# A change to a kernel

A Trainium2 kernel in raw Bass. Each change is traced through the code before it is run; then its result is given, and at the end why.

## The inputs

From the reference program:

~~~python
kernel_name = 'mk_conv_seq_d2_conv_nhwc768_r4_295d19'
~~~

The reference program's inputs, by name, type and shape:

~~~text
x: float32 [1, 48, 48, 192]
L0_conv_qkv_w: float32 [192, 576]
L0_conv_qkv_b: float32 [576]
L0_conv_proj_w: float32 [192, 192]
L0_conv_proj_b: float32 [192]
L0_conv_rel_pos_h: float32 [95, 16]
L0_conv_rel_pos_w: float32 [95, 16]
L0_conv_ln1_g: float32 [192]
L0_conv_ln1_b: float32 [192]
L0_conv_ln2_g: float32 [192]
L0_conv_ln2_b: float32 [192]
L0_conv_mlp_w1: float32 [192, 768]
L0_conv_mlp_b1: float32 [768]
L0_conv_mlp_w2: float32 [768, 192]
L0_conv_mlp_b2: float32 [192]
L1_conv_g1: float32 [192]
L1_conv_be1: float32 [192]
L1_conv_g2: float32 [192]
L1_conv_be2: float32 [192]
L1_conv_w1: float32 [8, 24, 24, 2]
L1_conv_b1: float32 [8, 24, 2]
L1_conv_w2: float32 [8, 24, 24, 2]
L1_conv_b2: float32 [8, 24, 2]
L1_conv_fc1_w: float32 [192, 768]
L1_conv_fc1_b: float32 [768]
L1_conv_fc2_w: float32 [768, 192]
L1_conv_fc2_b: float32 [192]
~~~

## The kernel

This version passes the check below. Parts that the changes do not touch are left out, as marked.

~~~python
from contextlib import ExitStack
import concourse.bass as bass
from concourse import mybir
F32 = mybir.dt.float32
F16 = mybir.dt.float16
ALU = mybir.AluOpType
ACT = mybir.ActivationFunctionType
AX = mybir.AxisListType.X
ds = bass.ds
S = 48
N = S * S
C = 192
C2 = C // 2
NH = 12
HD = C // NH
SCALE = HD ** -0.5
T = 96
NT = N // T
CT = 4
NC = NT // CT
CW = CT * T
HID = 4 * C
HM = HID // 128
KT = N // 128
QW = 2 * CW
NQ = N // QW
STEPS = NQ * KT
GS = STEPS // NQ
MP = 5
MW = 464
GT = KT // NQ
GU = GT * MP
LEAD = 15
H3 = 3
OR = 6
OT = S // OR
# ... lines 37 to 40 left out
NV = 9
QR = 3 * HD + 4 * R3
# ... lines 43 to 47 left out
def chunks(body):
    for c in range(NC):
        body(c, c + 1 < NC)
# ... lines 51 to 53 left out
def norm_chunk(dve, nc, src, stats, mv, rstd, dst, sem, n, dst_free, beside_root=lambda: None):
    dve.nop(nofuse=True)
    for t in range(CT):
        ins = nc.vector.bn_stats(stats[:, t, :], src[:, t, :])
# ... lines 58 to 68 left out
    for t in range(CT):
        ins = nc.vector.tensor_scalar(dst[:, t, :], src[:, t, :], mv[:, t, 0:1], rstd[:, 1, t:t + 1],
# ... lines 71 to 75 left out
def build(nc, d, out):
    ctx = ExitStack()
    with ctx:
        def sb(name, shape, dt=F32, where=ctx):
            return where.enter_context(nc.sbuf_tensor(name, shape, dt))
# ... lines 81 to 84 left out
        kq_d = nc.dram_tensor("kq_d", (2, 2, C, N), F16).ap()
        qw_d = nc.dram_tensor("qw_d", (2, C, N), F16).ap()
        rel_d = nc.dram_tensor("rel_d", (2, NH, S, 2, N), F16).ap()
        m_d = nc.dram_tensor("m_d", (2, QW), F16).ap()
        u1_d = nc.dram_tensor("u1_d", (S, 2, KF, C), F32).ap()
        x3_d = nc.dram_tensor("x3_d", (N, C), F32).ap()
        u2_d = nc.dram_tensor("u2_d", (S, 2, KF, C), F32).ap()
        with ExitStack() as r:
            khl = sb("khl", [C2, 2, 4, 2, CW], F16, r)
        with ExitStack() as r:
# ... lines 95 to 100 left out
        w_up = [sb("w_up0", [C2, 2, 2, HID], F16)]
        w_dn = [sb("w_dn0", [128, 2, HM, C], F16)]
# ... lines 103 to 116 left out
        with ExitStack() as r:
            qc0, kc0 = (sb(n, [128, N], F16, r) for n in ("qc0", "kc0"))
# ... lines 119 to 123 left out
        khlw = sb("khlw", [C2, 2, 2, 2, CW], F16)
        mx_p = sb("mx_p", [128, KT, MP])
        mx = sb("mx", [128, KT])
        mneg = sb("mneg", [GT, 128], F16)
        rden = sb("rden", [T, 2 * CT])
        half_of = sb("half_of", [2 * S, 2])
        with ExitStack() as r:
            rel = [sb(f"rel{i}", [2 * S, S, S], F32, r) for i in range(2)]
            rel_hi = [sb(f"rel_hi{i}", [2 * S, S, S], F16, r) for i in range(2)]
            xnt = [sb(f"xnt{i}", [C2 + 1, 2, CW], F32, r) for i in range(2)]
            xnk = [sb(f"xnk{i}", [C2 + 1, 2, CW], F32, r) for i in range(2)]
            xin2 = [xin, sb("xin1", [T, CT, C], F32, r)]
        with ExitStack() as r:
            stage = [[sb(f"stage_{part}{i}", [2 * S, H3, N], F16, r) for part in ("hi", "lo")] for i in range(2)]
        with ExitStack() as r:
            x1 = sb("x1", [T, NT, C], F32, r)
            xnt_all = sb("xnt_all", [C2, NC, 2, 2, CW], F16, r)
            r3 = sb("r3", [T, NT, C], F32, r)
        ka = sb("ka", [128, 2, N], F16)
        qv = sb("qv", [128, 2, NV, QW], F16)
        qc1, kc1 = (sb(n, [128, N], F16) for n in ("qc1", "kc1"))
        qc, kc = (qc0, qc1), (kc0, kc1)
        spare = sb("spare", [128, 2 * N], F16)
        with ExitStack() as r:
# ... lines 148 to 154 stand in the diff
            o_sb = sb("o_sb", [128, 2, CW], F32, r)
            w_up_f = [sb(f"w_up_f{i}", [C2, 2, HID], F32, r) for i in range(2)]
            w_dn_f = [sb(f"w_dn_f{i}", [128, HM, C], F32, r) for i in range(2)]
        with ExitStack() as r:
            hid_f = sb("hid_f", [128, HM, CW], F32, r)
        f_x = sb("f_x", [C2, 2, KG, 2, S])
        f_a = sb("f_a", [C2, 2, KG, 2, S])
        f_r = sb("f_r", [C2, 2, KG, 2, S])
        f_y = sb("f_y", [2 * S, KG, C])
        f_c = sb("f_c", [2 * S, KG, C])
        f_o = sb("f_o", [2 * S, KG, C])
        f_u = sb("f_u", [2 * S, KG, C])
        h1 = sb("h1", [T, CT, C])
        hid = sb("hid", [128, HM, 2, CW], F16)
        u_sb = sb("u_sb", [4 * KF, CT, C])
        w_up.append(sb("w_up1", [C2, 2, 2, HID], F16))
        w_dn.append(sb("w_dn1", [128, 2, HM, C], F16))
        xnt_f = sb("xnt_f", [C2, 2, CW])
        y_sb = sb("y_sb", [T, CT, C])
        f_in = sb("f_in", [2 * S, 2, KG, C])
        at_t = sb("at_t", [C2 + 1, 2, CW])
# ... lines 176 to 203 left out
        k_out = [sem("k_out0"), sem("k_out1")]
# ... lines 205 to 207 left out
        qh_in = [sem(f"qh_in{i}") for i in range(NC // 2)]
# ... lines 209 to 211 left out
        op_lo = sem("op_lo")
        q_out = [sem("q_out0"), sem("q_out1")]
        q_first = sem("q_first")
        q_rest = sem("q_rest")
        onehot_k_in = [sem("onehot_k_in0"), sem("onehot_k_in1")]
        onehot_c_in = [sem("onehot_c_in0"), sem("onehot_c_in1")]
        c_in = [sem("c_in0"), sem("c_in1")]
        k_in = [sem("k_in0"), sem("k_in1")]
        qv_in = [sem("qv_in0"), sem("qv_in1")]
# ... lines 221 to 223 left out
        at_one = sem("at_one")
        v_in = sem("v_in")
        unit_ps = sem("unit_ps")
        unit_ok = sem("unit_ok")
        mx_red = sem("mx_red")
        m_out = sem("m_out")
# ... lines 230 to 279 left out
        def load(eng, dst, src):
            eng.dma_start(dst, src, allow_slow_non_contiguous=True).then_inc(consts, 16)
            NCONST[0] += 16
        def load_weights(eng):
# ... lines 284 to 291 left out
            for i, nm in enumerate(("L0_conv_mlp_b2", "L1_conv_g1", "L1_conv_be1", "L1_conv_fc2_b")):
                load(eng, rows[:, i, :], d[nm].rearrange("(o c) -> o c", o=1).to_broadcast([128, C]))
        def load_transforms(eng):
# ... lines 295 to 298 left out
            for r in range(2):
                load(eng, f_b2[r * S:(r + 1) * S, :], d["f_b2"][r:r + 1, :].to_broadcast([S, C]))
# ... lines 301 to 309 left out
        assert GU * 6 == 2 * GS * 5
        GROUP_K = LEAD % 5 + 5
        ROW_STORES = 16 * 4
        def units(first, last):
            at = {x: [] for x in range(2 * STEPS)}
            for x in range(2 * STEPS):
                k = x // 6 * 5 + x % 6 + LEAD
                if x % 6 < 5:
                    if not (last and k // GU >= NQ - 1):
                        at[x].append(("max", k // GU + 1, k % GU))
                elif k % GU == GROUP_K and not (last and k // GU >= NQ):
                    at[x].append(("mt", k // GU, 0))
            for q in range(NQ):
                if not (first and q == 0):
                    at[2 * q * GS + 11].append(("out", q - 1, 0))
            return at
        def chunk_of(x, c):
            return x[:, ds(c, 1), :, :, :].rearrange("p o k l t -> p (o k) l t")
        def is_at(n, head):
            return isinstance(n, int) and n == head
        def units_of(n):
            return units(is_at(n, 0), is_at(n, NH - 1))
# ... lines 332 to 338 stand in the diff
        def units_before(n):
            return len(before) + (0 if is_at(n, 0) else n * U_HEAD - 1)
        def units_to(n, kind, group):
            return units_before(n) + [u[:2] for u in flat(n)].index((kind, group)) + 1
        FREE_BANK = 2
        M_STEP = 13
        def ring_slot(n, p, u):
            if is_at(n, NH - 1) and flat(n)[u][:2] == ("out", 1):
                return FREE_BANK
            return (len(before) + (0 if is_at(n, 0) else p * U_HEAD - 1) + u) % RING
        def s4(p, s):
            return (p * STEPS + s) % 4
        RING = 3
        assert U_HEAD % RING == 0 and MW * (MP - 1) < N <= MW * MP <= 512 * MP
        POOL_TILES = 4
# ... lines 354 to 368 stand in the diff
            def load_x(c):
                wait_used(sp, ln1["out"], c - 1)
                sp.dma_start(xin2[c % 2][:, :, :], x_t[:, c * CT:(c + 1) * CT, :]).then_inc(x_in[c % 2], 16)
            def load_q96(k, c2):
                cols = slice(2 * c2 * CW, 2 * (c2 + 1) * CW)
                for r, part in enumerate((0, 1, 0)):
                    src = (kq_d[1, part], qw_d[part])[k][:, cols].rearrange("(x m) t -> m x t", m=2 * HD)
                    dst = q96[k][2 * HD * r:2 * HD * (r + 1), :, :, cols].rearrange("p g i t -> p (g i) t")
                    sp.dma_start(dst, src).then_inc(qw_in if k else qh_in[c2], 16)
            def load_q_rows(c2):
                for c in (2 * c2, 2 * c2 + 1):
                    sp.wait_ge(q_rows_out[c % 2], 32 * (c // 2 + 1))
                load_q96(0, c2)
            def load_q_columns(c2):
                for c in (2 * c2, 2 * c2 + 1):
                    sp.wait_ge(kqw_out[c % 2], 32 * (c // 2 + 1))
                load_q96(1, c2)
            def first(dst, src):
                sp.dma_start(dst, src, allow_slow_non_contiguous=True).then_inc(first_in, 16)
            def load_table(i):
                table = (d["c_rel_h"], d["c_rel_w"])[i]
                sp.dma_start(rel[i][:, :, :].rearrange("p x y -> p (x y)"),
                             table[0:HD].rearrange("c x y -> c (x y)").unsqueeze(0)
                             .to_broadcast([6, HD, S * S])).then_inc(rel_in[i], 16)
# ... lines 393 to 400 left out
            sp.dma_start(mask[:, :], d["c_mask"][0:2 * HD, :].unsqueeze(0).to_broadcast([3, 2 * HD, 3]))\
              .then_inc(mask_in, 16)
            for c in range(NC):
                if c + 3 < NC:
# ... lines 405 to 408 left out
                for i in (2, 3, 0, 1):
                    dst = kq_d[i // 2, :, (i % 2) * C2:(i % 2 + 1) * C2, c * CW:(c + 1) * CW]
                    sp.dma_start(dst.rearrange("l p t -> p l t"), khl[:, c % 2, i, :, :])\
                      .then_inc((k_out if i < 2 else q_rows_out)[c % 2], 16)
# ... lines 413 to 415 left out
                for i in range(2):
                    dst = qw_d[:, i * C2:(i + 1) * C2, c * CW:(c + 1) * CW]
                    sp.dma_start(dst.rearrange("l p t -> p l t"), khlw[:, c % 2, i, :, :]).then_inc(kqw_out[c % 2], 16)
                if c in (2, 4):
                    load_q_columns(c // 2 - 1)
            load_q_rows(NC // 2 - 1)
            load_q_columns(NC // 2 - 1)
            sp.dma_start(sel[:, :, :], d["c_sel"]).then_inc(sel_in, 16)
            def load_c(n, p, step=None):
                parts = [(qc[p][0:HD, :], kq_d[1, 0:1, ds(n * HD, HD), :]),
                         (kc[p][0:HD, :], kq_d[0, 0:1, ds(n * HD, HD), :])]
                for ab in range(2):
                    parts.append((qc[p][HD + ab * S:HD + (ab + 1) * S, :], rel_d[ab, ds(n, 1), :, 0, :]))
                for i, (dst, src) in enumerate(parts):
                    if step is not None:
                        sp.wait_ge(s_ps, step + i)
                    sp.dma_start(dst, src.rearrange("o p t -> (o p) t")).then_inc(c_in[p], 16)
            def load_k(n, p, step=None):
                for r, part in enumerate((0, 0, 1)):
                    if step is not None:
                        sp.wait_ge(s_ps, step + r)
                    sp.dma_start(ka[r * HD:(r + 1) * HD, p, :],
                                 kq_d[0, part:part + 1, ds(n * HD, HD), :].rearrange("o p t -> (o p) t"))\
                      .then_inc(k_in[p], 16)
            def load_qv(n, q, b, step=None):
                def rows(ab, i):
                    return rel_d[ab, ds(n, 1), i * R3:(i + 1) * R3, :, q * QW:(q + 1) * QW]\
                        .rearrange("o r h t -> (r h) o t").to_broadcast([2 * R3, 3, QW])
                v3 = qv[:, b, :, :].rearrange("p (i j) t -> p i j t", j=3)
                parts = [(qv[r * HD:(r + 1) * HD, b, :, :],
                          kq_d[1, part:part + 1, ds(n * HD, HD), q * QW:(q + 1) * QW]
                          .rearrange("o p t -> p o t").to_broadcast([HD, NV, QW]))
                         for r, part in enumerate((0, 1, 0))]
                for i in range(3):
                    r = 3 * HD
                    parts.append((v3[r:r + 2 * R3, i, :, :], rows(0, i)))
                    r += 2 * R3
                    parts.append((v3[r:r + 2 * R3, :, i, :], rows(1, i)))
                for i, (dst, src) in enumerate(parts):
                    if step is not None:
                        wait_used(sp, s_ps, step + i)
                    sp.dma_start(dst, src).then_inc(qv_in[b], 16)
            def m_through_dram(n, p, q, count):
                b = (p + q) % 2
                sp.wait_ge(unit_ok, count)
                sp.dma_start(m_d[b].rearrange("(k t) -> k t", t=128), mneg[:, :]).then_inc(m_out, 16)
                sp.wait_ge(m_out, 16 * (n * NQ + q + 1))
                sp.dma_start(qv[QR:QR + 1, b, :, :],
                             m_d[b:b + 1, :].unsqueeze(1).to_broadcast([1, NV, QW])).then_inc(qv_in[b], 16)
            def period(n, p):
                last = is_at(n, NH - 1)
                for q in range(1, NQ):
                    step = n * STEPS + (q - 1) * GS
                    load_qv(n, q, (p + q) % 2, step)
                    m_through_dram(n, p, q, units_to(n, "mt", q))
                    if q == 1 and not last:
                        load_k(n + 1, 1 - p, step + M_STEP)
                    if q == 2 and not last and not is_at(n, NH - 2):
                        load_c(n + 2, p, step + M_STEP)
                    if is_at(n, 0):
                        load_mlp(q - 1, step + M_STEP + 3)
                    if is_at(n, 1) and q == 1:
                        load_weights(sp)
                    if is_at(n, 1) and q == 2:
                        load_transforms(sp)
                    if is_at(n, 2):
                        load_filters(sp, q - 1)
                if last:
                    return
                load_qv(n + 1, 0, 1 - p, n * STEPS + (NQ - 1) * GS)
                m_through_dram(n + 1, 1 - p, 0, units_to(n, "mt", NQ))
            def store_rel(s, cols=slice(0, N), i0=0, i1=H3, done=None):
                first_head = 2 * H3 * (s // 2)
# ... lines 489 to 495 stand in the diff
                for k in range(2):
                    for h in range(2):
                        r = 3 * HD + 2 * R3 * k + h
# ... lines 499 to 531 stand in the diff
                sp.wait_ge(s_ps, step)
                sp.dma_start(w_up_f[i][:, :, :], d[up].rearrange("(k p) n -> p k n", p=C2)).then_inc(w_mlp_in, 16)
                sp.wait_ge(s_ps, step + 2)
                sp.dma_start(w_dn_f[i][:, :, :], d[dn].rearrange("(k p) n -> p k n", p=128)).then_inc(w_mlp_in, 16)
            def two_periods(i):
                period(2 * i, 0)
                period(2 * i + 1, 1)
            for i in range(NH // 2 - 1):
                two_periods(i)
            period(NH - 2, 0)
            period(NH - 1, 1)
            def load_xr(c):
                wait_used(sp, x1_ok, c)
                sp.dma_start(xin[:, :, :], x_t[:, ds(c * CT, CT), :]).then_inc(xr_in, 16)
            u1_t = u1_d.rearrange("(t a) r k c -> (a r k) t c", a=2)
            u2_t = u2_d.rearrange("(t a) r k c -> (a r k) t c", a=2)
            def store_u1(c):
                sp.wait_ge(u_ok, c + 1)
                sp.dma_start(u1_t[:, ds(c * CT, CT), :], u_sb[:, :, :]).then_inc(u_out, 16)
            def block0(c, more):
# ... lines 552 to 557 left out
            store_u1(NC - 1)
            sp.wait_ge(u_out, 16 * NC)
# ... lines 560 to 600 left out
            store_out(NC - 1)
            sp.wait_ge(y_out, 16 * NC)
        @block.gpsimd
        def _(pool):
# ... lines 605 to 614 left out
                for i in range(2):
                    pool.wait_ge(kq_lo, 4 * c + 3 + i)
                    nc.gpsimd.tensor_copy(khlw[:, c % 2, i, :, :].rearrange("p l (w h) -> p l w h", w=S),
                                          khl[:, c % 2, 2 + i, :, :].rearrange("p l (h w) -> p l w h", w=S))\
                      .then_inc(qw_ok, 1)
            norm_root(pool, nc, rstd, ln1, 0)
            norm_root(pool, nc, rstd, ln1, 1)
            pool.wait_ge(mask_in, 16)
            pool.wait_ge(ln1["rstd"], 2)
            nc.gpsimd.memset(mask[4 * HD:6 * HD, 2:3], -1.0).then_inc(halves, 1)
            pool.wait_ge(halves, 1)
            nc.gpsimd.tensor_copy(half_of[:, 1:2], mask[:, 0:1])
            nc.gpsimd.tensor_scalar(half_of[:, 0:1], mask[:, 0:1], -1.0, 1.0, ALU.mult, ALU.add).then_inc(halves, 1)
            for c in range(NC):
                if c + 2 < NC:
                    norm_root(pool, nc, rstd, ln1, c + 2)
                columns_first(c)
            pool.wait_ge(op_ps, 4 * OT)
            pool.wait_ge(q_first, 32)
            pool.wait_ge(q_rest, 32)
# ... lines 635 to 648 stand in the diff
            pool.wait_ge(w_scaled, 4)
            for i in range(2):
                for f, hi in ((w_up_f[i], w_up[i][:, :, 0, :]), (w_dn_f[i], w_dn[i][:, 0, :, :])):
                    nc.gpsimd.tensor_copy(hi, f[:, :, :]).then_inc(w_hi, 1)
            pool.wait_ge(w_hi, 4)
            for i in range(2):
                for f, hi, lo in ((w_up_f[i], w_up[i][:, :, 0, :], w_up[i][:, :, 1, :]),
                                  (w_dn_f[i], w_dn[i][:, 0, :, :], w_dn[i][:, 1, :, :])):
                    nc.gpsimd.tensor_tensor(lo, f[:, :, :], hi, ALU.subtract).then_inc(w_pair, 1)
            for i in range(1, NH // 2):
                for p in range(2):
                    pool.wait_ge(pv_ps, (2 * i + p - 1) * PAIRS)
                    copy_v(2 * i + p, p)
            wait_consts(pool)
            def lo_of_hidden(c, sems, tiles=range(HM)):
                for m in tiles:
                    pool.wait_ge(sems["hi"], c * HM + m + 1)
                    nc.gpsimd.tensor_tensor(hid[:, m, 1, :], hid_f[:, m, :], hid[:, m, 0, :],
                                            ALU.subtract).then_inc(sems["lo"], 1)
            def bias_into(c, row, norm, done):
                pool.wait_ge(norm["out"], c + 1)
                x1_c = x1[:, ds(c * CT, CT), :]
                nc.gpsimd.tensor_tensor(x1_c, x1_c, rows[0:T, row:row + 1, :].to_broadcast([T, CT, C]),
                                        ALU.add).then_inc(done, 1)
# ... lines 673 to 687 left out
            skip(NC - 1)
            def bias_into_wide(c):
                pool.wait_ge(x3t_in[c % 2], 16 * (c // 2 + 1))
                x = x3t[:, c % 2, :, :]
                nc.gpsimd.tensor_tensor(x, x, rows[:, 3:4, :].to_broadcast([128, 3, C]), ALU.add).then_inc(x3b_ok, 1)
# ... lines 693 to 700 left out
        def _(act):
# ... lines 702 to 708 left out
                return x.rearrange("p (j a b) -> p a j b", j=3, b=R3)
            def gain_bias(c):
                act.wait_ge(t1_ps, c + 1)
                wait_used(act, v_ps, c - 1)
                for k in range(2):
                    nc.scalar.activation(xnt[c % 2][0:C2, k, :], ps[0:C2, k, 0:CW], ACT.Identity,
                                         bias=shift[0][:, k:k + 1], scale=gain[0][:, k:k + 1])
                    nc.scalar.activation(in_key_order(xnk[c % 2][0:C2, k, :]),
                                         ps[0:C2, k, 0:CW].rearrange("p (a j b) -> p a j b", j=3, b=R3),
                                         ACT.Identity, bias=shift[0][:, k:k + 1],
                                         scale=gain[0][:, k:k + 1]).then_inc(xnt_ok, 1)
            gain_bias(0)
            def table_hi(i):
                act.wait_ge(rel_in[i], 16)
                nc.scalar.activation(rel_hi[i][:, :, :], rel[i][:, :, :], ACT.Copy).then_inc(rel_h16, 1)
            def table(i, e):
                act.wait_ge(rel_pair, i + 1)
                act.wait_ge(halves, 2)
                nc.scalar.activation(stat[i][:, :, e * S:(e + 1) * S], rel_hi[i][:, :, :], ACT.Copy,
                                     scale=half_of[:, e:e + 1]).then_inc(stat_done, 1)
# ... lines 729 to 737 stand in the diff
                wait_used(act, qw_ok, 2 * (c - 1))
                for i in range(4):
                    act.wait_ge(kq_ps, 4 * c + i + 1)
# ... lines 741 to 751 stand in the diff
                act.wait_ge(at_ps, c + 1)
                wait_used(act, pr_ps, c)
                nc.scalar.activation(at_t[0:C2, :, :], ps[0:C2, bank:bank + 2, 0:CW], ACT.Copy).then_inc(att_ok, 1)
            def norm_transposed(c, i, ps_sem, done, bank=4):
                act.wait_ge(ps_sem, c + 1)
                wait_used(act, x_lo, c + i * NC)
                for k in range(2):
                    nc.scalar.activation(xnt_f[:, k, :], ps[0:C2, bank + k, 0:CW], ACT.Identity,
                                         bias=shift[1 + i][:, k:k + 1], scale=gain[1 + i][:, k:k + 1])\
                      .then_inc(done, 1)
                act.wait_ge(done, 2 * c + 2)
                nc.scalar.activation(chunk_of(xnt_all, c)[:, :, 0, :], xnt_f[:, :, :], ACT.Copy).then_inc(x_hi, 1)
            def period(n, p):
                for s in range(STEPS):
                    act.wait_ge(s_ps, n * STEPS + s + 1)
                    if not (is_at(n, 0) and s < 4):
                        act.wait_ge(pv_ps, n * PAIRS + (s - 4) // 2 + 1)
                    nc.scalar.activation(prob[:, s4(p, s), :].rearrange("p (a b) -> p a b", a=2),
                                         ps[:, 3 + 2 * (s % 2):5 + 2 * (s % 2), 0:CW],
                                         ACT.Exp).then_inc(p_ok, 1)
# ... lines 772 to 828 left out
            spectrum(NC - 1)
# ... lines 830 to 863 left out
        def _(pe):
# ... lines 865 to 874 left out
            def transposes(src, bank):
                for k in range(2):
                    for t in range(CT):
                        ins = nc.tensor.transpose(ps[0:C2, bank + k, t * T:(t + 1) * T],
                                                  src[:, t, k * C2:(k + 1) * C2], ident[0:T, 0:T])
# ... lines 880 to 888 left out
            for c in range(NC):
                if c + 1 < NC:
# ... lines 891 to 907 left out
            pe.wait_ge(v_ok, 3 * NC)
            pe.wait_ge(kq_lo, 4 * NC)
            def op_tile(s, i):
                g, tile = s // 2, OP_ORDER.index((s, i))
                if tile >= 4:
                    pe.wait_ge(op_lo, tile - 3)
                for j in range(OR):
                    r, bank = OR * i + j, ps[0:2 * S, 2 * (tile % 4) + j // 3, 0:9 * S]
                    if s % 2 == 0:
                        x = q96[0][:, g, :, r * S:(r + 1) * S]
                        o = bank.rearrange("p (n y) -> p n y", n=H3)[:, :, (j % 3) * S:(j % 3 + 1) * S]
                    else:
                        x = q96[1][:, g, :, :].rearrange("p i (b w h) -> p (i b) w h", b=NC, w=S)[:, :, r, :]
                        o = bank.rearrange("p (y x z) -> p y x z", y=3, z=8)[:, j % 3, :, :]
                    ins = mm(o, stat[s % 2][:, r, :], x)
                ins.then_inc(op_ps, 1)
            for s, i in OP_ORDER:
                if s == 0:
                    pe.wait_ge(qh_in[(OR * (i + 1) - 1) // 16], 48)
                elif s == 1 and i == 0:
                    pe.wait_ge(qw_in, 48 * NC // 2)
                op_tile(s, i)
            pe.wait_ge(op_lo, 4 * OT)
            pe.wait_ge(onehot_c_in[0], 16)
            def ring_unit(n, p, unit, count, slot):
# ... lines 933 to 937 left out
                if kind == "max" and q == 0 and k == 0:
                    pe.wait_ge(c_in[hp], 64 * ((n // 2) + 1 + (p if other else 0)))
                if not (isinstance(count, int) and count < RING):
                    ends = is_at(n, NH - 1) and kind == "out" and group > 0
                    pe.wait_ge(unit_ok, count - (0 if ends else RING - 1))
                if kind == "max":
                    qt, w = q * GT + k // MP, k % MP * MW
                    end = min(w + MW, N)
                    mm_quarters(slot, end - w, qc[hp][0:HD + 2 * S, qt * 128:(qt + 1) * 128],
                                kc[hp][0:HD + 2 * S, w:end]).then_inc(unit_ps, 1)
                elif kind == "mt":
# ... lines 949 to 957 left out
                                                   sel[:, :, :].rearrange("p h c -> p (h c)"), start=True,
                                                   stop=True, tile_position=(0, c))
                    ins.then_inc(unit_ps, 1)
            def attn_transposed(c, bank=4):
                if c > 1:
                    pe.wait_ge(unit_ok, U_ALL)
                wait_used(pe, xn2_ok, 2 * c)
                transposes(attn[:, c * CT:(c + 1) * CT, :], bank).then_inc(at_ps, 1)
            def project(c, bank=6):
                pe.wait_ge(att_ok, c + 1)
                for t in range(CT):
                    for k in range(2):
                        ins = mm(ps[0:T, bank + t // 2, (t % 2) * C:(t % 2 + 1) * C],
                                 at_t[0:C2 + k, k, t * T:(t + 1) * T], w_proj[0:C2 + k, k, :],
                                 start=(k == 0), stop=(k == 1))
                ins.then_inc(pr_ps, 1)
            def norm_transposed(c, norm, done, bank=4):
                pe.wait_ge(norm["out"], c + 1)
                transposes(xh2[0], bank).then_inc(done, 1)
# ... lines 977 to 983 stand in the diff
                k0, q = (s % GS) * 128, s // GS
                if j == 0 and (s >= 2 or not is_at(n, 0)):
                    pe.wait_ge(p_ok, n * STEPS + s - 1)
                v = (2 - s % GS // 6) * 3 + 2 - s % 3
                if s % GS == 0 and j == 0:
                    pe.wait_ge(qv_in[(p + q) % 2], 160 * (3 * (n // 2) + (3 * p + q) // 2 + 1))
                ins = mm_quarters(3 + 2 * (s % 2) + j, CW, ka[0:QR + 1, p, k0:k0 + 128],
                                  qv[0:QR + 1, (p + q) % 2, v, j * CW:(j + 1) * CW])
                if j == 1:
                    ins.then_inc(s_ps, 1)
            def values(n, p, s):
                q = s // GS
                pe.wait_ge(p_ok, n * STEPS + s + 2)
                if s % GS == 0 and not (is_at(n, 0) and q == 0):
                    pe.wait_ge(o_ok, n * NQ + q)
                for e in range(2):
                    for j in range(2):
                        r = 32 * (2 * e + j)
                        ins = nc.tensor.matmul(ps[r:r + 32, 7, 0:CW], v_ext[:, p, (s + e) % GS, :],
                                               prob[:, s4(p, s + e), j * CW:(j + 1) * CW],
                                               start=(s % GS == 0), stop=(s % GS == GS - 2),
                                               tile_position=(0, r))
                ins.then_inc(pv_ps, 1)
            def period(n, p):
                at, u = units_of(n), 0
                if is_at(n, 1):
                    pe.wait_ge(onehot_k_in[1], 80)
                pe.wait_ge(k_in[p], 48 * ((n // 2) + 1))
                def slot_units(x):
                    nonlocal u
                    if is_at(n, NH - 1):
                        if x == AT_SLOT:
# ... lines 1016 to 1021 stand in the diff
                            norm_transposed(0, ln2, t2_ps, 0)
                    for unit in at[x]:
                        ring_unit(n, p, unit, units_before(n) + u, ring_slot(n, p, u))
                        u += 1
                for s in range(0, STEPS, 2):
                    scores(n, p, s, 0)
                    scores(n, p, s, 1)
                    slot_units(2 * s)
                    scores(n, p, s + 1, 0)
                    slot_units(2 * s + 1)
                    scores(n, p, s + 1, 1)
                    slot_units(2 * s + 2)
                    if s == 0 and not is_at(n, 0):
                        values(n - 1, 1 - p, STEPS - 2)
                    if s == 0:
                        pe.wait_ge(v_in, n + 1)
                    else:
                        values(n, p, s - 2)
                    slot_units(2 * s + 3)
# ... lines 1041 to 1049 left out
            def up(c, i, sems, before_tile):
# ... lines 1051 to 1062 left out
                pe.wait_ge(x_hi, i * NC + c + 1)
                hi_products(0)
                hi_products(1)
                pe.wait_ge(x_lo, i * NC + c + 1)
# ... lines 1067 to 1109 left out
            def block0(c, more):
# ... lines 1111 to 1116 left out
                if is_at(c, 0):
                    pe.wait_ge(unit_ok, U_ALL)
# ... lines 1119 to 1127 left out
            pe.wait_ge(u_ok, NC - 1)
            stay_awake(34, 4, hid[:, 0, 0, :])
            dft(NC - 1)
# ... lines 1131 to 1167 left out
            pe.wait_ge(up0["sum"], NC)
            pe.wait_ge(u_ok, NC)
# ... lines 1170 to 1192 left out
            pe.wait_ge(fu_ok, G)
            inverse_w(0)
            stay_awake(30, 3, hid[:, 0, 0, :])
            norm_transposed(0, ln4, t4_ps)
            stay_awake(8, 3, hid[:, 0, 0, :])
            chunks(block1)
        @block.vector
        def _(dve):
            def norm1(c):
                dve.wait_ge(x_in[c % 2], 16 * (c // 2 + 1))
                norm_chunk(dve, nc, xin2[c % 2], stats, mv, rstd, xh2[c % 2], ln1, c,
                           lambda: wait_used(dve, t1_ps, c - 1))
            norm1(0)
            norm1(1)
            def table_parts(i):
                dve.wait_ge(rel_h16, i + 1)
                dve.wait_ge(halves, 1)
                nc.vector.scalar_tensor_tensor(out=rel_hi[i][:, :, :], in0=rel_hi[i][:, :, :],
                                               scalar=mask[:, 2:3], in1=rel[i][:, :, :],
                                               op0=ALU.mult, op1=ALU.add).then_inc(rel_pair, 1)
# ... lines 1213 to 1220 stand in the diff
                    nc.vector.tensor_tensor(lo, x, hi, ALU.subtract).then_inc(kq_lo, 1)
                dve.wait_ge(v_ps, c + 1)
                for j in range(3):
                    nc.vector.tensor_copy(v_all[:, :, ds(c * 3 + j, 1), :].rearrange("p n o c -> p n (o c)"),
                                          ps[:, 6 + j // 2, (j % 2) * C:(j % 2 + 1) * C]
# ... lines 1226 to 1233 stand in the diff
            for c in range(2):
                dve.wait_ge(k_out[c], 32 * NC // 2)
                dve.wait_ge(q_rows_out[c], 32 * NC // 2)
            def lo_of_input(c, i):
                dve.wait_ge(x_hi, i * NC + c + 1)
                x = chunk_of(xnt_all, c)
                nc.vector.tensor_tensor(x[:, :, 1, :], xnt_f[:, :, :], x[:, :, 0, :], ALU.subtract).then_inc(x_lo, 1)
            def projected(c, bank=6, beside_root=lambda: None):
                dve.wait_ge(pr_ps, c + 1)
                dve.wait_ge(xr_in, 16 * (c + 1))
                x1_c = x1[:, ds(c * CT, CT), :]
                nc.vector.tensor_tensor(x1_c.rearrange("p (a b) c -> p a (b c)", a=2), ps[0:T, bank:bank + 2, 0:2 * C],
                                        xin[:, :, :].rearrange("p (a b) c -> p a (b c)", a=2),
                                        ALU.add).then_inc(x1_ok, 1)
                dve.wait_ge(x1_ok, c + 1)
                norm_chunk(dve, nc, x1_c, stats, mv, rstd, xh2[0], ln2, c,
                           lambda: wait_used(dve, t2_ps, c), beside_root)
            def ring_unit(n, p, unit, count, slot):
                kind, group, k = unit
                q = group % NQ
                dve.wait_ge(unit_ps, count + 1)
                if kind == "max":
                    if k == 0:
                        wait_used(dve, mx_red, 0 if is_at(n, 0) and group < NQ else n * NQ + group - 2)
                    nc.vector.tensor_reduce(mx_p[:, q * GT + k // MP, k % MP:k % MP + 1], ps[:, slot, 0:min(MW, N - k % MP * MW)], AX,
                                            ALU.max).then_inc(unit_ok, 1)
                    if k == GU - 1:
                        dve.wait_ge(unit_ok, count + 1)
                        nc.vector.tensor_reduce(mx[:, q * GT:(q + 1) * GT], mx_p[:, q * GT:(q + 1) * GT, :], AX,
                                                ALU.max).then_inc(mx_red, 1)
                elif kind == "mt":
                    if not (is_at(n, 0) and group == 0):
                        dve.wait_ge(m_out, 16 * (n * NQ + group))
                    nc.vector.tensor_scalar(mneg[:, :], ps[0:GT, slot, 0:128], -1.0, None,
                                            ALU.mult).then_inc(unit_ok, 1)
                else:
# ... lines 1270 to 1272 left out
                    dve.wait_ge(unit_ok, count)
# ... lines 1274 to 1276 left out
                    nc.vector.tensor_tensor(a.rearrange("p (h t) c -> p h t c", h=2), o[:, :, :, 0:HD],
                                            r.unsqueeze(3).to_broadcast([T, 2, CT, HD]),
                                            ALU.mult).then_inc(unit_ok, 1)
# ... lines 1280 to 1284 left out
            for u, unit in enumerate(before):
# ... lines 1286 to 1309 left out
            def block0(c, more):
# ... lines 1311 to 1322 left out
                nc.vector.tensor_tensor(h1[:, :, :], xh2[1][:, :, :],
                                        rows[0:T, 1:2, :].to_broadcast([T, CT, C]), ALU.mult).then_inc(h1_mul, 1)
                dve.wait_ge(h1_mul, c + 1)
                nc.vector.tensor_tensor(h1[:, :, :], h1[:, :, :],
                                        rows[0:T, 2:3, :].to_broadcast([T, CT, C]), ALU.add).then_inc(h1_ok, 1)
            chunks(block0)
            for g in range(G):
# ... lines 1330 to 1334 left out
                nc.vector.tensor_tensor(f_y[:, 0:4, :].rearrange("p (a b) c -> p a b c", a=2),
                                        ps[0:2 * S, 4:6, 0:2 * C].rearrange("p a (b c) -> p a b c", b=2),
                                        f_b2[:, :].unsqueeze(1).unsqueeze(1).to_broadcast([2 * S, 2, 2, C]), ALU.add)
# ... lines 1338 to 1343 left out
            dve.wait_ge(r3_ok, NC)
# ... lines 1345 to 1379 left out
def constants():
# ... lines 1381 to 1392 left out
    rh, rw = rh.reshape(N), rw.reshape(N)
    x = np.arange(R3)[:, None]
    row, col = rh % R3 == x, rw % R3 == x
    c["c_onehot"] = np.concatenate([row, row, col, col, np.ones((1, N))]).astype(np.float16)
# ... lines 1397 to 1423 left out
def kernel(**inputs):
# ... lines 1425 to 1428 left out
    arrays = {"x": np.ascontiguousarray(inputs["x"]).reshape(N, C),
# ... lines 1430 to 1443 left out
    out = nc.dram_tensor("out_0", (N, C), F32, kind="ExternalOutput").ap()
# ... lines 1445 to 1447 left out
~~~

## The check

Each version is built for the chip and then run in the instruction-level simulator with its race detector on. The run must end, and the outputs must be finite and agree with the reference within bounds. A version can fail by a data race, a semaphore race, a deadlock, NaN or inf, wrong values, a read of memory that it has not written, or a refusal by the build. The simulator fills memory that was never written with NaN and refuses most reads of bytes that still belong to an earlier tile.

## Change 1, to the kernel above

~~~diff
--- before.py
+++ after.py
@@ -148,7 +148,13 @@
             stage.append([sb(f"stage_{part}2", [2 * S, H3, N], F16, r) for part in ("hi", "lo")])
         with ExitStack() as r:
             q96 = [sb(f"q96_{k}", [2 * S, 2, H3, N], F16, r) for k in ("h", "w")]
-            stat = [sb(f"stat{i}", [2 * S, S, 2 * S], F16, r) for i in range(2)]
+            stat1 = sb("stat1", [2 * S, S, 2 * S], F16, r)
+            stat = [sb("stat0", [2 * S, S, 2 * S], F16, r), stat1]
+        with ExitStack() as r:
+            sb("below_hi3", [128, 2 * H3 * N], F16, r)
+            hi3 = sb("stage_hi3", [2 * S, H3, N], F16, r)
+            sb("below_lo3", [128, H3 * N + 2 * S * S], F16, r)
+            stage.append([hi3, sb("stage_lo3", [2 * S, H3, N], F16, r)])
         with ExitStack() as r:
             v_ext = sb("v_ext", [128, 2, KT, 32], F32, r)
             prob = sb("prob", [128, 4, QW], F32, r)
@@ -332,7 +338,7 @@
         def flat(n):
             return [u for x in range(2 * STEPS) for u in units_of(n)[x]]
         before = [("max", 0, k) for k in range(GU)] + [("max", 1, k) for k in range(LEAD)]
-        before.insert(GU + GROUP_K, ("mt", 0, 0))
+        before.insert(GU + 1, ("mt", 0, 0))
         U_HEAD = len(flat(1))
         U_ALL = len(before) + len(flat(0)) + (NH - 2) * U_HEAD + len(flat(NH - 1)) + 1
         PAIRS = STEPS // 2
@@ -354,15 +360,16 @@
         AT_SLOT, PROJECT_SLOT, NORM_SLOT = 64, 72, 92
         OP_ORDER = [(s, i) for tiles in (range(5), range(5, OT)) for s in (0, 2) for i in tiles]
         OP_ORDER += [(s, i) for s in (1, 3) for i in range(OT)]
+        STAGE_OF = (0, 2, 1, 3)
         def op_done(s, i):
             return OP_ORDER.index((s, i)) + 1
         def operand_tiles(s, i):
             b = 2 * (OP_ORDER.index((s, i)) % 4)
             if s % 2 == 0:
-                o = [x[:, :, i * OR * S:(i + 1) * OR * S].rearrange("p n (b y) -> p b n y", b=2) for x in stage[(0, 2, 1, 1)[s]]]
+                o = [x[:, :, i * OR * S:(i + 1) * OR * S].rearrange("p n (b y) -> p b n y", b=2) for x in stage[STAGE_OF[s]]]
                 return o, ps[0:2 * S, b:b + 2, 0:9 * S].rearrange("p b (n y) -> p b n y", n=H3)
             o = [x[:, :, :].rearrange("p n (h w) -> p (n h) w", w=S)[:, :, i * OR:(i + 1) * OR]
-                 .rearrange("p x (b y) -> p x b y", b=2) for x in stage[(0, 2, 1, 1)[s]]]
+                 .rearrange("p x (b y) -> p x b y", b=2) for x in stage[STAGE_OF[s]]]
             return o, ps[0:2 * S, b:b + 2, 0:9 * S].rearrange("p b (y x) -> p x b y", y=3)
         @block.sync
         def _(sp):
@@ -489,7 +496,7 @@
                 heads = rel_d[s % 2, first_head + 2 * i0:first_head + 2 * i1]
                 for hl in range(2):
                     sp.dma_start(heads[:, :, hl, cols].rearrange("(i e) r t -> (e r) i t", e=2),
-                                 stage[(0, 2, 1, 1)[s]][hl][:, i0:i1, cols]).then_inc(done or q_out[s // 2], 16)
+                                 stage[STAGE_OF[s]][hl][:, i0:i1, cols]).then_inc(done or q_out[s // 2], 16)
             def onehot_c(p):
                 sp.dma_start(kc[p][HD:HD + 2 * S, :], d["c_onehot_c"]).then_inc(onehot_c_in[p], 16)
             def onehot_k(p):
@@ -499,33 +506,36 @@
                         sp.dma_start(ka[r:r + 2 * R3 - 1:2, p, :], d["c_onehot"][(2 * k + h) * R3:(2 * k + h + 1) * R3, :])\
                           .then_inc(onehot_k_in[p], 16)
                 sp.dma_start(ka[QR:QR + 1, p, :], d["c_onehot"][4 * R3:4 * R3 + 1, :]).then_inc(onehot_k_in[p], 16)
+            def load_first_c():
+                for dst, src in ((qc, kq_d[1]), (kc, kq_d[0])):
+                    sp.dma_start(dst[0][0:HD, :], src[0, 0:HD, :]).then_inc(c_in[0], 16)
             onehot_c(0)
+            for c in range(2):
+                sp.wait_ge(k_out[c], 32 * NC // 2)
+            load_first_c()
             sp.wait_ge(op_lo, op_done(0, 3))
             store_rel(0, slice(0, N // 2))
-            sp.wait_ge(op_lo, op_done(2, 3))
+            sp.wait_ge(op_lo, op_done(0, OT - 1))
+            sp.dma_start(qc[0][HD:HD + S, :], stage[0][0][0:S, 0, :]).then_inc(c_in[0], 16)
+            store_rel(0, slice(N // 2, N))
+            sp.wait_ge(op_lo, op_done(1, OT - 1))
+            sp.dma_start(qc[0][HD + S:HD + 2 * S, :], stage[2][0][0:S, 0, :]).then_inc(c_in[0], 16)
+            store_rel(1, i0=0, i1=1, done=q_first)
+            sp.wait_ge(q_out[0], ROW_STORES)
+            sp.wait_ge(c_in[0], 64)
+            load_k(0, 0)
+            onehot_k(0)
+            sp.wait_ge(q_first, 32)
+            load_qv(0, 0, 0)
+            store_rel(1, i0=1, done=q_rest)
             store_rel(2, slice(0, N // 2))
-            sp.wait_ge(op_lo, op_done(0, OT - 1))
-            store_rel(0, slice(N // 2, N))
-            sp.wait_ge(op_lo, op_done(2, OT - 1))
             store_rel(2, slice(N // 2, N))
-            sp.wait_ge(op_lo, op_done(1, OT - 1))
-            store_rel(1, i0=0, i1=1, done=q_first)
-            for c in range(2):
-                sp.wait_ge(k_out[c], 32 * NC // 2)
-            sp.wait_ge(q_out[0], ROW_STORES)
-            sp.wait_ge(q_first, 32)
-            load_c(0, 0)
-            load_k(0, 0)
-            load_qv(0, 0, 0)
-            onehot_k(0)
-            store_rel(1, i0=1, done=q_rest)
             sp.wait_ge(op_lo, op_done(3, OT - 1))
             store_rel(3)
             onehot_k(1)
             sp.wait_ge(q_rest, 32)
             sp.wait_ge(q_out[1], ROW_STORES + 32)
             onehot_c(1)
-            m_through_dram(0, 0, 0, before.index(("mt", 0, 0)) + 1)
             load_c(1, 1)
             def load_mlp(i, step):
                 up, dn = (("L0_conv_mlp_w1", "L0_conv_mlp_w2"), ("L1_conv_fc1_w", "L1_conv_fc2_w"))[i]
@@ -635,14 +645,14 @@
             nc.gpsimd.memset(v_ext[:, :, :, HD:HD + 1], 1.0)
             nc.gpsimd.memset(v_ext[:, :, :, HD + 1:32], 0.0).then_inc(v_one, 1)
             pool.wait_ge(v_one, 1)
-            nc.gpsimd.memset(at_t[C2:C2 + 1, 1, :], 1.0).then_inc(at_one, 1)
-            pool.wait_ge(at_one, 1)
             pool.wait_ge(v_ok, 3 * NC)
             def copy_v(n, p):
                 nc.gpsimd.tensor_copy(v_ext[:, p, :, 0:HD],
                                       v_all[:, ds(n, 1), :, :].rearrange("p o j c -> p (o j) c")).then_inc(v_in, 1)
             copy_v(0, 0)
             copy_v(1, 1)
+            pool.wait_ge(q_out[1], ROW_STORES + 32)
+            nc.gpsimd.memset(at_t[C2:C2 + 1, 1, :], 1.0).then_inc(at_one, 1)
             pool.wait_ge(w_mlp_in, 64)
             for w in w_up_f + w_dn_f:
                 nc.gpsimd.tensor_scalar(w[:, :, :], w[:, :, :], WS, None, ALU.mult).then_inc(w_scaled, 1)
@@ -729,9 +739,9 @@
             for c in range(NC):
                 if c + 1 < NC:
                     gain_bias(c + 1)
-                if c in (1, 2):
-                    table_hi(c - 1)
-                for t in ((), (), (), (0, 1), (2,), (3,))[c]:
+                if c in (1, 3):
+                    table_hi(c // 2)
+                for t in ((), (), (0,), (), (1,), (2, 3))[c]:
                     table(t // 2, t % 2)
                 wait_used(act, q_rows_out[c % 2], 32 * (c // 2))
                 wait_used(act, k_out[c % 2], 32 * (c // 2))
@@ -741,11 +751,14 @@
                     nc.scalar.activation(khl[:, c % 2, i, 0, :], ps[0:C2, 2 + i, 0:CW], ACT.Copy).then_inc(kq_hi, 1)
             act.wait_ge(stat_done, 4)
             for tile, (s, i) in enumerate(OP_ORDER):
-                if s == 3 and i == 0:
-                    act.wait_ge(q_out[1], ROW_STORES)
                 act.wait_ge(op_ps, tile + 1)
                 out_hi, x = operand_tiles(s, i)
                 nc.scalar.activation(out_hi[0], x, ACT.Copy).then_inc(op_hi, 1)
+            act.wait_ge(unit_ok, before.index(("mt", 0, 0)) + 1)
+            act.dma_start(m_d[0].rearrange("(k t) -> k t", t=128), mneg[:, :]).then_inc(m_out, 16)
+            act.wait_ge(m_out, 16)
+            act.dma_start(qv[QR:QR + 1, 0, :, :],
+                          m_d[0:1, :].unsqueeze(1).to_broadcast([1, NV, QW])).then_inc(qv_in[0], 16)
             act.wait_ge(q_first, 32)
             act.wait_ge(q_rest, 32)
             def attn_transposed(c, bank=4):
@@ -977,7 +990,6 @@
             for u, unit in enumerate(before):
                 ring_unit(0, 0, unit, u, u % RING)
             pe.wait_ge(v_one, 1)
-            pe.wait_ge(at_one, 1)
             pe.wait_ge(onehot_k_in[0], 80)
             pe.wait_ge(sel_in, 16)
             def scores(n, p, s, j):
@@ -1016,6 +1028,7 @@
                             pe.wait_ge(unit_ok, units_before(n) + u)
                             attn_transposed(0, 0)
                         if x == PROJECT_SLOT:
+                            pe.wait_ge(at_one, 1)
                             project(0, 0)
                         if x == NORM_SLOT:
                             pe.wait_ge(x1_ok, 1)
@@ -1213,8 +1226,8 @@
             for c in range(NC):
                 if c + 2 < NC:
                     norm1(c + 2)
-                if c in (1, 2):
-                    table_parts(c - 1)
+                if c in (1, 3):
+                    table_parts(c // 2)
                 for i in range(4):
                     dve.wait_ge(kq_hi, 4 * c + i + 1)
                     lo, hi, x = khl[:, c % 2, i, 1, :], khl[:, c % 2, i, 0, :], ps[0:C2, 2 + i, 0:CW]
@@ -1226,8 +1239,6 @@
                                           .rearrange("p (n c) -> p n c", c=HD)).then_inc(v_ok, 1)
             dve.wait_ge(stat_done, 4)
             for tile, (s, i) in enumerate(OP_ORDER):
-                if s == 3 and i == 0:
-                    dve.wait_ge(q_out[1], ROW_STORES)
                 dve.wait_ge(op_hi, tile + 1)
                 (out_hi, out_lo), x = operand_tiles(s, i)
                 nc.vector.tensor_tensor(out_lo, x, out_hi, ALU.subtract).then_inc(op_lo, 1)
~~~

### Trace

1. Hunks in order.
- Allocation: `stat1` is now allocated before `stat0`. A new scope adds `stage[3]` (`stage_hi3`, `stage_lo3`) above two pad tensors.
- `before.insert`: the first "mt" unit moves from index GU+GROUP_K = 35 to GU+1 = 31.
- `STAGE_OF = (0, 2, 1, 3)`: s=3 writes `stage[3]` instead of `stage[1]`. `operand_tiles` and `store_rel` follow it.
- Sync: `load_c(0, 0)` is replaced by `load_first_c` and two SBUF-to-SBUF copies into `qc[0]` on `c_in[0]`. Stores and loads are reordered. The waits on `op_done(2, 3)` and `op_done(2, OT-1)` are removed. The first `m_through_dram` is removed.
- Pool: the `at_t` memset moves behind a `q_out[1]` wait.
- Act: the `table_hi` and `table` schedule changes, the `q_out[1]` wait is removed, and two DMAs are added on `m_out` and `qv_in[0]`.
- PE: the `at_one` wait moves to PROJECT_SLOT.
- DVE: `table_parts` runs at c = 1, 3, and the `q_out[1]` wait is removed.

2. Layout, in bytes per partition from the common base B of the scoped regions. The pads imply that closed scopes share that base.
- One stage tile is 3·2304·2 = 13824, and each `q96` is 27648. `q96_h` is [0, 27648), `q96_w` is [27648, 55296), `stat1` is [55296, 64512), `stat0` is [64512, 73728).
- `below_hi3` is 2·3·2304·2 = 27648, so `hi3` is [27648, 41472). `below_lo3` is (6912+4608)·2 = 23040, so `lo3` is [64512, 78336).
- Taken with the `q96` scope at base B, `hi3` would lie on the first half of `q96_w`, and `lo3` on `stat0` and 4608 bytes beyond.
- `ka` (9216), `qv` (2·9·768·2 = 27648), `qc1`, `kc1` (4608 each) and `spare` (9216) are persistent and total 55296. They are allocated after the earlier scopes close and before the scope holding `v_ext`.
- The `q96` scope and the new scope both follow `spare` by line number, so they share the base after `spare`, and the overlap above holds.
- The persistent tensors from `f_x` to `at_t` start at that base too: `f_x`, `f_a`, `f_r`, then on. `at_t` may fall under `lo3`, which fits the moved memset. KG is left out, so its offset cannot be formed.

3. Does `hi3` overwrite `q96_w` while PE still reads it?
- `q96[1]` is [96, 2, H3, N], so g=0 is its first 13824 bytes, exactly `hi3`.
- s=1 tiles read `q96[1][:, 0]` and s=3 tiles read `q96[1][:, 1]`, the second half.
- OP_ORDER has 16 tiles of s=0 and 2, then s=1 at 16..23 and s=3 at 24..31. Act writes `hi3` first at tile 24 after `act.wait_ge(op_ps, 25)`. The Trainium skill ("PSUM — Partial Sum Buffer") states that matmuls start and complete in program order, so every s=1 read is finished by then. Closed by that wait.

4. Does `lo3` overwrite `stat0` too early? `stat[0]` is read by even s only, tiles 0..15. DVE writes `lo3` from tile 24 after `op_hi >= 25`, which follows `op_ps >= 25`. `stat1`, still read by s=3, ends at 64512 and is untouched. The swap of allocation order is what makes this hold. The removed `q_out[1]` waits guarded reuse of `stage[1]`, which s=3 no longer writes.

5. `c_in[0]` count: two DMAs in `load_first_c` plus two copies give 64, matching PE's `64 * ((n // 2) + 1)` at n=0. `load_c(2, 0)` comes much later and raises it to 128.
- `load_first_c` reads `kq_d[0]` behind the `k_out` waits. It reads `kq_d[1]` behind the `q_rows_out` waits in `load_q_rows(2)`, which reach 32·3 = 96 on both semaphores.
- Head 0 in `store_rel` is i=0, e=0, partitions 0..47, hl=0. So `stage[0][0][0:S, 0, :]` equals `rel_d[0, 0, :, 0, :]`, and `stage[2][0][0:S, 0, :]` equals `rel_d[1, 0, :, 0, :]`.
- They are issued after `op_lo >= op_done(0,7)` = 13 and `op_done(1,7)` = 24, and `op_lo` follows `op_hi`. Destinations start at partitions 16 and 64, and shapes are [48, 2304] fp16 on both sides.

6. Is `qc0` free this early? It sits in a scope at lines 117–118 and aliases neighbours whose order is left out. The first printed scope, at lines 92–93, holds `khl`. `kc[0]` rows are written by `onehot_c(0)` at this same point in both versions. `load_first_c` stands behind completion of all `k_out` and `q_rows_out` stores and the `kqw_out` waits, which follow Pool's reads of `khl`. The printed users of `khl` are therefore finished.

7. Are `ka` and `qv` free? They share bytes with the `rel`/`xnt` scope and with `stage[0]`, `stage[1]`, measured from their own base.
- `stage[0]` is [0, 27648) and `stage[1]` is [27648, 55296). `ka` is [0, 9216), `qv` is [9216, 36864), with b=0 at [9216, 23040) and b=1 at [23040, 36864). `qc1` and `kc1` are [36864, 46080).
- `load_k(0,0)`, `onehot_k(0)` and `load_qv(0,0,0)` land in `stage[0]`. Its DMA readers are `store_rel(0)` and the new copy. `q_out[0] >= ROW_STORES` = 64 covers the two calls of two DMAs, and only s=0 stores have been issued on it, since s=1 uses `q_first` and `q_rest`. `sp.wait_ge(c_in[0], 64)` covers the copy.
- `qv` b=1, `qc1` and `kc1` land in `stage[1]`, read by `store_rel(2)`. They follow `q_out[1] >= 96`: 64 from s=2 and 32 from s=3.

8. `store_rel(2)` without its own waits: `op_lo >= 24` already exceeds `op_done(2,7)` = 16. Ordered.

9. Act's new DMAs. The second writes `qv[QR, 0]`, inside `stage[0]` bytes, on one partition. QR = 48+4·R3, and R3 = 16 from 48/3, so QR = 112, above the 96 partitions of `stage`. No overlap with the stores results.
- `m_d[0]` reads `mneg` after `unit_ok >= 32`, the count sync's removed call would use. `m_out` reaches 16, then sync's q=1 call waits for 32 after `units_to(0,"mt",1)`, and DVE rewrites `mneg` only after `m_out >= 16`.
- `qv_in[0]`: nine DMAs plus one give 160, PE's first wait. The next increments on b=0 come at q=2, behind `s_ps` waits.
- Deadlock? Act reaches the wait after all 32 tiles. PE's units need `op_lo >= 32` and `c_in[0]`, neither of which needs later Act work.

10. The earlier "mt". PE's lines for "mt" are left out, so its `mx_red` wait cannot be quoted. DVE increments `mx_red` after unit 29 without needing unit 30, so no cycle arises. `len(before)` stays 46, and ring slots remain `u % 3` on both engines.

11. Tables. Act: c=1 `table_hi(0)`, c=2 `table(0,0)`, c=3 `table_hi(1)`, c=4 `table(0,1)`, c=5 `table(1,0)` and `table(1,1)`. DVE's `table_parts(0)` at c=1 and `table_parts(1)` at c=3 each precede the `rel_pair` waits by a chunk. `stat_done` still totals 4.

12. `at_t` memset. It follows `q_out[1] >= 96`, so the `lo3` store is complete. PE waits `at_one` before `project(0, 0)`. The memset now has no Pool self-wait, but no later printed Pool instruction touches `at_t`. `v_ext` and `prob` start at B and end at 16896, below `hi3`. `o_sb` and `w_up_f` rise over `hi3`, and `load_mlp` comes after sync's `q_out[1]` wait. `o_sb` is [16896, 19968), clear of it.

13. Weighing. No printed access is left unordered and all counts agree. The riskiest new access is the write of `hi3` over the g=0 half of `q96_w`, closed by `act.wait_ge(op_ps, tile + 1)`. The residual risk is a race on aliases in the left-out allocation lines, for `qc0` and the tail of `lo3`. The forecast is a pass.

Verdict before the run: it passes the check (chance of passing: 77 in 100).

### Result

The version failed with a data race.

~~~text
RaceCondition: Serialization hazard (Pool instruction with Q7 core 6 writing SBUF partitions 96-111 then Pool instruction with Q7 core 0 writing SBUF partitions 96-111): the earlier instruction is Pool instruction #36 and engine Pool is only synchronized with Pool instructions through #34 when the current instruction issues; two Q7 cores both reading, or both writing, the same 16 SBUF partitions at the same time can corrupt data and hang the Pool engine (seen on trn2 hardware). Make the Pool engine wait for the earlier instruction's completion before it issues the current one.
Earlier instruction:
I-1330 :  PL TensorCopy out=[dt.float32@v_ext_set+576:[[1152, 128], [32, 18], [1, 16]]] in=[dt.float32@v_all_set+288:[[3456, 128], [1, 288]]]  update:S[v_in]++1
Current instruction:
I-1332 :  PL Memset wait:S[q_out1]>=96 out=[dt.float32@at_t_set+74112:[[768, 1], [1, 384]]] mode=Const constant=1065353216  update:S[at_one]++1
~~~

## Trying a fix

The message names two Pool writes to partitions 96-111. Instruction #36 is `copy_v(1, 1)`: 128 partitions from partition 0, so core 6 serves them. The current one is the `at_t` memset, whose operand starts at partition C2 = 96, so core 0 does. Pool is synchronized only through #34, since it waits on `v_one` before the two copies; `q_out[1]` orders neither copy. The change set this off by moving the memset behind `copy_v` with no wait for the copies. A repair must wait for both copies, so `v_in` at 2 before the memset. The same slip follows it: the `tensor_scalar` on `w_dn_f` uses core 6 on partitions 96-111 with nothing awaiting the memset, so `at_one` must be awaited there. Pool waits keep the late placement, which restoring the old position would lose.

~~~diff
--- before.py
+++ after.py
@@ -653,5 +653,7 @@
             copy_v(1, 1)
             pool.wait_ge(q_out[1], ROW_STORES + 32)
+            pool.wait_ge(v_in, 2)
             nc.gpsimd.memset(at_t[C2:C2 + 1, 1, :], 1.0).then_inc(at_one, 1)
+            pool.wait_ge(at_one, 1)
             pool.wait_ge(w_mlp_in, 64)
             for w in w_up_f + w_dn_f:
~~~

`copy_v(0, 0)` and `copy_v(1, 1)` raise `v_in` to exactly 2, and later increments come from Pool after this wait. `at_one` reaches 1 by the memset itself. Neither wait needs later work, so no cycle arises. Both sides of the memset are then ordered within Pool. The remaining risk is a second race hidden by the early stop, in the left-out allocations or the new Act DMAs; the printed `m_out` and `qv_in[0]` counts agree, so a pass is likelier. Chance of passing: 80 in 100.

The patched version passed the check.

The run confirms that the patched version passes, though it was not run on a chip. The patch cures the fault and keeps the late memset; it gives up only Pool's freedom to start its next work beside the copies or the memset. The two waits ran together, so the need for `at_one` is not proven by a run. That wait could also stand just before the first `w_dn_f` scaling.

## Why change 1 failed

Two Q7 cores must not both read, or both write, the same 16 partitions at once, even in different tensors; the rule comes from the message. The Trainium skill ("GPSIMD Engine Reference") says consecutive Pool instructions are no barrier between cores. In the passing kernel, `pool.wait_ge(v_one, 1)` before the memset and `pool.wait_ge(at_one, 1)` after it protected these lines. Moving the memset behind the copies, with no wait for them, made the reported pair; deleting the `at_one` wait opened only the memset's later side. The message reports corruption and hangs seen on trn2.

The trace in hindsight. Step 12 went wrong: "The memset now has no Pool self-wait, but no later printed Pool instruction touches `at_t`." It assumed that Pool instructions conflict only through shared bytes, and it looked only at later instructions, not at the one in front. Step 1 left out the deleted `pool.wait_ge(at_one, 1)`.

Three smaller errors:
- Step 7 places `qv` b=1 in `stage[1]`, but [23040, 27648) lies in `stage[0]`; the earlier `q_out[0]` and `c_in[0]` waits cover that part.
- Step 12 says `o_sb` rises over `hi3`, yet it ends at 19968, below 27648; `w_up_f0` ends at 26112, so only `w_up_f1` and what follows reach it.
- Step 11 says each `table_parts` precedes the `rel_pair` waits by a chunk, but `table_parts(1)` runs at c = 3 and its waits come at c = 5, two chunks later; the order holds.

Step 13's "No printed access is left unordered" is false for the same reason as step 12: `copy_v(1, 1)` and the memset are both printed, and no wait orders them. Its residual risk pointed at left-out allocation lines, not at this pair. The patched version passed with no change to the layout, the DMA order or the counts that the trace examined.

To carry over. When a GpSimd instruction is moved, or a Pool wait beside it is deleted, look for Pool instructions before and after it that start at another partition, so that a different core serves the same 16 partitions. Where both read or both write those partitions, even in different tensors, check that a wait still makes the earlier one complete before the later one issues. A wait on a DMA semaphore provides that order only if the DMA itself was ordered behind the earlier Pool instruction's completion; here `q_out[1]` was not.
